# A change to a kernel

A Trainium2 kernel in Tile for eight cores. Each change is traced through the code before it is run; then its result is given, and at the end why.

## The inputs

From the reference program:

~~~python
kernel_name = 'mk_prb_d1_jaxref_r8_2254c7'
~~~

The reference program's inputs, by name, type and shape, before any split over the cores:

~~~text
L0_attn_x: bfloat16 [2, 1024, 512]
L0_attn_wq_a: bfloat16 [192, 512]
L0_attn_q_norm_w: bfloat16 [192]
L0_attn_wq_b: bfloat16 [6144, 192]
L0_attn_wkv_a: bfloat16 [128, 512]
L0_attn_kv_norm_w: bfloat16 [64]
L0_attn_wkv_b: bfloat16 [8192, 64]
L0_attn_wo: bfloat16 [512, 4096]
L0_ffn_w12: bfloat16 [1024, 512]
L0_ffn_b12: bfloat16 [1024]
L0_ffn_w3: bfloat16 [512, 512]
L0_ffn_b3: bfloat16 [512]
~~~

## The kernel

This version passes the check below.

~~~python
from collections import deque
import numpy as np
import ml_dtypes
import concourse.bass as bass
from concourse import mybir
BF = mybir.dt.bfloat16
F16 = mybir.dt.float16
F32 = mybir.dt.float32
AF = mybir.ActivationFunctionType
ALU = mybir.AluOpType
ET = mybir.EngineType
G8 = [list(range(8))]
C8 = ("core_a", "core_b", "hbm")
def input_shard_spec():
    return {
        "L0_attn_x": ("core_a", None, None),
        "L0_attn_wq_b": (C8, None),
        "L0_attn_wkv_b": (C8, None),
        "L0_attn_wo": (None, C8),
        "L0_ffn_w12": (C8, None),
        "L0_ffn_w3": (C8, None),
    }
def _tables():
    bf = ml_dtypes.bfloat16
    ident = np.eye(128, dtype=np.float32)
    perm = np.zeros((128, 128), np.float32)
    for hh in range(2):
        for i in range(32):
            for two in range(2):
                perm[hh * 64 + 2 * i + two, hh * 64 + two * 32 + i] = 1
    const = np.concatenate([ident, perm], axis=1).astype(bf)
    freqs = (1.0 / 10000.0 ** (np.arange(0, 64, 2, dtype=np.float32) / np.float32(64))).astype(np.float32)
    tabk = np.zeros((4, 128, 128), np.float32)
    tabq = np.zeros((4, 128, 512), np.float32)
    mask = np.zeros((4, 128, 128), np.float32)
    p = np.arange(128)
    for j in range(4):
        tok = 4 * np.arange(256) + j
        ang = (tok[None, :].astype(np.float32) * freqs[p % 32][:, None]).astype(np.float32)
        sign = np.where((p % 64) < 32, 1.0, -1.0)[:, None]
        tabq[j, :, 0:256] = np.cos(ang)
        tabq[j, :, 256:512] = np.sin(ang) * sign
        for i in range(2):
            t = (512 * i + 4 * p + j)[:, None].astype(np.float32)
            a = (t * freqs[None, :]).astype(np.float32)
            tabk[j, :, 32 * i:32 * i + 32] = np.cos(a)
            tabk[j, :, 64 + 32 * i:96 + 32 * i] = np.sin(a)
        key = 4 * (p % 32) + p // 32
        ok = (key[:, None] <= (4 * np.arange(32) + j)[None, :]).astype(np.float32)
        mask[j] = np.tile(ok, (1, 4))
    return const, tabk, tabq.astype(np.float16), mask.astype(bf)
def kernel(tc, ins, outs):
    nc = tc.nc
    out = outs[0]
    x = ins["L0_attn_x"]
    const_np, tabk_np, tabq_np, mask_np = _tables()
    const_d = nc.inline_tensor(const_np, name="const_tab")
    tabk_d = nc.inline_tensor(tabk_np, name="ropek_tab")
    tabq_d = nc.inline_tensor(tabq_np, name="ropeq_tab")
    mask_d = nc.inline_tensor(mask_np, name="mask_tab")
    with (
        tc.sbuf_pool(name="sb", bufs=1) as sb,
        tc.sbuf_pool(name="wk", bufs=2) as wk,
        tc.sbuf_pool(name="pt", bufs=6) as pt,
        tc.psum_pool(name="ps", bufs=1) as ps,
    ):
        def S_tile(shape, dt, name):
            return ps.tile(shape, dt, tag="S", bufs=3, name=name)
        def M_tile(shape, dt, name):
            return ps.tile(shape, dt, tag="M", bufs=2, name=name)
        W1all = sb.tile([96, 2, 8, 512], BF, name="W1all")
        kall = sb.tile([128, 8, 256], BF, name="kall")
        fall = sb.tile([128, 8, 768], BF, name="fall")
        oall = sb.tile([128, 2, 8, 512], BF, name="oall")
        og = sb.tile([128, 2, 8, 512], BF, name="og")
        def row(ap):
            return ap.rearrange("j p f -> p (j f)")
        cst = sb.tile([128, 256], BF, name="cst")
        wqn = sb.tile([128, 4, 192], BF, name="wqn")
        wkvb = sb.tile([128, 8, 64], BF, name="wkvb")
        wqp = sb.tile([128, 2, 192], BF, name="wqp")
        wkva = sb.tile([128, 512], BF, name="wkva")
        wqa = sb.tile([96, 2, 512], BF, name="wqa")
        w12 = sb.tile([128, 512], BF, name="w12")
        w3 = sb.tile([64, 512], BF, name="w3")
        xq = sb.tile([128, 2, 512], BF, name="xq")
        tabk = sb.tile([128, 128], F32, name="tabk")
        tabq = sb.tile([128, 512], F16, name="tabq")
        mask = sb.tile([128, 128], BF, name="mask")
        wo = sb.tile([128, 4, 512], BF, name="wo")
        kvw = sb.tile([128, 64], BF, name="kvw")
        b3 = sb.tile([128, 512], BF, name="b3")
        qnw_b = sb.tile([96, 2], BF, name="qnw_b")
        b12_b = sb.tile([128, 8], BF, name="b12_b")
        wqb = ins["L0_attn_wq_b"].rearrange("(h d) k -> d h k", h=4)
        man = tc.manual_schedule(engines={ET.PE, ET.Activation, ET.DVE, ET.Pool, ET.SP})
        col = tc.collective(replica_groups=G8, shared_outs=[W1all[:], kall[:], fall[:], oall[:], og[:]], sems=8, stream="w")
        ident, perm_p = cst[:, 0:128], cst[:, 128:256]
        mhalf = sb.tile([128, 4], F32, name="mhalf")
        Cv = sb.tile([128, 8, 65], BF, name="Cv")
        def rstd_of(dst, var, eps, mul, n):
            t = wk.tile([128, n], F32, tag="rs_t", name="rs_t")
            nc.vector.tensor_scalar(out=t[:], in0=var, scalar1=mul, scalar2=eps, op0=ALU.mult, op1=ALU.add)
            nc.gpsimd.tensor_tensor(out=dst, in0=t[:], in1=mhalf[:, 0:n], op=ALU.pow)
        with man, col as cc:
            j_sp = nc.sync.partition_id() % 4
            b_dve = nc.vector.partition_id() // 4
            nc.gpsimd.memset(mhalf[:], -0.5)
            nc.gpsimd.memset(Cv[:, :, 64:65], 1.0)
            xs = x[0].rearrange("(i p j) h -> p i j h", p=128, j=4)
            nc.scalar.dma_start(out=cst[:], in_=const_d[:, :])
            nc.scalar.dma_start(out=wkva[:], in_=ins["L0_attn_wkv_a"][:, :])
            nc.scalar.dma_start(out=wqn[:], in_=wqb[0:128])
            nc.sync.dma_start(out=xq[:], in_=xs[:, :, bass.ds(j_sp, 1), :].rearrange("p i j h -> p i (j h)"))
            nc.scalar.dma_start(out=wkvb[:], in_=ins["L0_attn_wkv_b"].rearrange("(h d) c -> d h c", d=128))
            for hh in range(2):
                nc.scalar.dma_start(out=wqp[64 * hh:64 * hh + 64], in_=wqb[128:192, hh::2, :])
            nc.sync.dma_start(out=tabk[:], in_=row(tabk_d[bass.ds(j_sp, 1), :, :]))
            nc.sync.dma_start(out=kvw[:], in_=ins["L0_attn_kv_norm_w"].rearrange("(o c) -> o c", o=1).to_broadcast([128, 64]))
            nc.sync.dma_start(out=wqa[:], in_=ins["L0_attn_wq_a"].rearrange("(k p) h -> p k h", p=96))
            nc.sync.dma_start(out=qnw_b[:], in_=ins["L0_attn_q_norm_w"].rearrange("(k p) -> p k", p=96))
            nc.sync.dma_start(out=tabq[:], in_=row(tabq_d[bass.ds(j_sp, 1), :, :]))
            nc.sync.dma_start(out=w12[:], in_=ins["L0_ffn_w12"][:, :])
            nc.sync.dma_start(out=w3[:], in_=ins["L0_ffn_w3"][:, :])
            nc.sync.dma_start(out=mask[:], in_=row(mask_d[bass.ds(j_sp, 1), :, :]))
            nc.sync.dma_start(out=wo[:], in_=ins["L0_attn_wo"].rearrange("(n p) d -> p n d", p=128))
            nc.sync.dma_start(out=b12_b[:], in_=ins["L0_ffn_b12"].rearrange("(r p) -> p r", p=128))
            nc.sync.dma_start(out=b3[:], in_=ins["L0_ffn_b3"].rearrange("(o c) -> o c", o=1).to_broadcast([128, 512]))
            s_w1, s_k, s_f, s_o, s_g = cc.sems[0:2], cc.sems[2], cc.sems[3], cc.sems[4:6], cc.sems[6:8]
            def send(dst, src, sem):
                inc = cc.remote_dma_broadcast_einops(dst, src, remote_sem=sem, repeat="R p f -> S p R f")
                cc.wait_inc(sem, inc, acquire=[dst])
            def bank(tag, shape, dt, name):
                return ps.tile(shape, dt, tag=tag, bufs=1, name=name)
            warm = sb.tile([128, 4], F32, name="warm")
            nc.scalar.activation(out=warm[:], in_=mhalf[:], func=AF.Exp)
            st = sb.tile([128, 2, 6], F32, name="st")
            mv = sb.tile([128, 2, 2], F32, name="mv")
            for i in range(2):
                nc.vector.bn_stats(out=st[:, i, :], in_=xq[:, i, :])
                nc.vector.bn_aggr(out=mv[:, i, :], in_=st[:, i, :])
            rs = sb.tile([128, 2], F32, name="rs")
            rstd_of(rs[:], mv[:, :, 1], 1e-5, 1.0, 2)
            xn = sb.tile([128, 2, 512], BF, name="xn")
            for i in range(2):
                nc.vector.tensor_scalar(out=xn[:, i, :], in0=xq[:, i, :], scalar1=mv[:, i, 0:1], scalar2=rs[:, i:i + 1],
                                        op0=ALU.subtract, op1=ALU.mult)
            wkvaT = sb.tile([128, 4, 128], BF, name="wkvaT")
            pst = S_tile([128, 4, 128], BF, "wkvaT_ps")
            for kc in range(4):
                nc.tensor.transpose(pst[:, kc, :], wkva[:, 128 * kc:128 * kc + 128], ident)
            nc.scalar.copy(out=wkvaT[:], in_=pst[:])
            W1 = sb.tile([96, 2, 2, 2, 128], BF, name="W1")
            qcps = S_tile([96, 2, 2, 2, 64], F32, "qc_ps")
            for p in range(2):
                for kh in range(2):
                    for hh in range(2):
                        h = 2 * p + hh
                        nc.tensor.matmul(qcps[:, p, kh, 1 - hh, :], wqn[:, h, 96 * kh:96 * kh + 96], wkvb[:, 2 * h, :],
                                         start=True, stop=True)
            peps = S_tile([96, 2, 2, 128], BF, "pe_ps")
            for p in range(2):
                for kh in range(2):
                    nc.tensor.transpose(peps[:, p, kh, :], wqp[:, p, 96 * kh:96 * kh + 96], perm_p)
            def w1_evict(p):
                nc.scalar.copy(out=W1[:, p, 0], in_=qcps[:, p].rearrange("a k h c -> a k (h c)"))
                nc.scalar.copy(out=W1[:, p, 1], in_=peps[:, p])
            def w1_send(p):
                send(W1all[:, p], W1[:, p].rearrange("a t k c -> a (t k c)"), s_w1[p])
            w1_evict(0)
            w1_send(0)
            xT = sb.tile([128, 4, 256], BF, name="xT")
            for i in range(2):
                pst = M_tile([128, 4, 128], BF, "xT_ps")
                for kc in range(4):
                    nc.tensor.transpose(pst[:, kc, :], xn[:, i, 128 * kc:128 * kc + 128], ident)
                if i == 0:
                    nc.scalar.copy(out=xT[:, :, 0:128], in_=pst[:])
                else:
                    nc.vector.tensor_copy(out=xT[:, :, 128:256], in_=pst[:])
            wqaT = sb.tile([128, 4, 192], BF, name="wqaT")
            pst = bank("acc", [128, 4, 192], BF, "wqaT_ps")
            for kc in range(4):
                for kh in range(2):
                    nc.tensor.transpose(pst[:, kc, 96 * kh:96 * kh + 96], wqa[:, kh, 128 * kc:128 * kc + 128], ident[0:96, 0:96])
            nc.scalar.copy(out=wqaT[:], in_=pst[:])
            kvps = bank("pv0", [128, 2, 128], F32, "kv_ps")
            for i in range(2):
                for kc in range(4):
                    nc.tensor.matmul(kvps[:, i, :], xT[:, kc, 128 * i:128 * i + 128], wkvaT[:, kc, :], start=kc == 0, stop=kc == 3)
            ssq = sb.tile([128, 2], F32, name="kssq")
            junk = sb.tile([128, 192], F32, name="junk")
            for i in range(2):
                nc.scalar.activation(out=junk[:, 0:64], in_=kvps[:, i, 0:64], func=AF.Square, accum_out=ssq[:, i:i + 1])
            kcat = sb.tile([128, 2, 128], BF, name="kcat")
            kpay = sb.tile([128, 256], BF, name="kpay")
            pe = kvps[:, :, 64:128].rearrange("p i (f two) -> p two i f", two=2)
            ck = tabk[:, 0:64].rearrange("p (i f) -> p i f", i=2)
            sk = tabk[:, 64:128].rearrange("p (i f) -> p i f", i=2)
            rt = sb.tile([128, 4, 2, 32], F32, name="rt")
            nc.vector.tensor_tensor(out=rt[:, 0], in0=pe[:, 0], in1=ck, op=ALU.mult)
            nc.vector.tensor_tensor(out=rt[:, 1], in0=pe[:, 1], in1=sk, op=ALU.mult)
            krs = sb.tile([128, 2], F32, name="krs")
            rstd_of(krs[:], ssq[:], 1e-6, 1.0 / 64, 2)
            nc.vector.tensor_tensor(out=rt[:, 2], in0=pe[:, 0], in1=sk, op=ALU.mult)
            nc.vector.tensor_tensor(out=rt[:, 3], in0=pe[:, 1], in1=ck, op=ALU.mult)
            nc.vector.tensor_tensor(out=kcat[:, :, 0:32], in0=rt[:, 0], in1=rt[:, 1], op=ALU.subtract)
            nc.vector.tensor_tensor(out=kcat[:, :, 32:64], in0=rt[:, 2], in1=rt[:, 3], op=ALU.add)
            kTps = S_tile([128, 256], BF, "kT_ps")
            for i in range(2):
                nc.vector.scalar_tensor_tensor(out=kcat[:, i, 64:128], in0=kvps[:, i, 0:64], scalar=krs[:, i:i + 1], in1=kvw[:],
                                               op0=ALU.mult, op1=ALU.mult)
            qaps = bank("pv1", [128, 2, 192], F32, "qa_ps")
            for i in range(2):
                for kc in range(4):
                    nc.tensor.matmul(qaps[:, i, :], xT[:, kc, 128 * i:128 * i + 128], wqaT[:, kc, :], start=kc == 0, stop=kc == 3)
            for i in range(2):
                nc.tensor.transpose(kTps[:, 128 * i:128 * i + 128], kcat[:, i, :], ident)
            nc.vector.tensor_copy(out=kpay[:], in_=kTps[:])
            send(kall[:], kpay[:], s_k)
            qssq = sb.tile([128, 2], F32, name="qssq")
            for i in range(2):
                nc.scalar.activation(out=junk[:], in_=qaps[:, i, :], func=AF.Square, accum_out=qssq[:, i:i + 1])
            w1_evict(1)
            qrs = sb.tile([128, 2], F32, name="qrs")
            rstd_of(qrs[:], qssq[:], 1e-6, 1.0 / 192, 2)
            w1_send(1)
            qan = sb.tile([128, 2, 192], BF, name="qan")
            for i in range(2):
                nc.vector.tensor_scalar(out=qan[:, i, :], in0=qaps[:, i, :], scalar1=qrs[:, i:i + 1], scalar2=None, op0=ALU.mult)
            qnw = sb.tile([96, 2], F32, name="qnw")
            nc.vector.tensor_copy(out=qnw[:], in_=qnw_b[:])
            qaT = sb.tile([96, 2, 256], BF, name="qaT")
            qTps = S_tile([96, 2, 256], BF, "qT_ps")
            fpay = sb.tile([128, 768], BF, name="fpay")
            pst = bank("acc", [128, 768], BF, "f_ps")
            for kc in range(4):
                nc.tensor.transpose(pst[:, 128 * kc:128 * kc + 128], w12[:, 128 * kc:128 * kc + 128], ident)
            for mc in range(4):
                nc.tensor.transpose(pst[:, 512 + 64 * mc:576 + 64 * mc], w3[:, 128 * mc:128 * mc + 128], ident[0:64, 0:64])
            nc.scalar.copy(out=fpay[:], in_=pst[:])
            for kh in range(2):
                for i in range(2):
                    nc.tensor.transpose(qTps[:, kh, 128 * i:128 * i + 128], qan[:, i, 96 * kh:96 * kh + 96], ident)
                nc.vector.tensor_scalar(out=qaT[:, kh, :], in0=qTps[:, kh, :], scalar1=qnw[:, kh:kh + 1], scalar2=None, op0=ALU.mult)
            QAs = [sb.tile([128, 8, 4, 32], BF, name=f"QA{s}") for s in range(4)]
            QBs = [sb.tile([128, 8, 4, 32], BF, name=f"QB{s}") for s in range(4)]
            cosq = tabq[:, 0:256].unsqueeze(1).to_broadcast([128, 2, 256])
            sinq = tabq[:, 256:512].unsqueeze(1).to_broadcast([128, 2, 256])
            def qproj(sp, half):
                p, u = sp // 2, sp % 2
                QA, QB = QAs[sp], QBs[sp]
                pss = []
                for ty in (1, 0):
                    pq = M_tile([128, 2, 256], F32, f"q{ty}_ps")
                    for rr in range(2):
                        r = 4 * u + 2 * half + rr
                        for kh in range(2):
                            nc.tensor.matmul(pq[:, rr, :], W1all[:, p, r, ty * 256 + kh * 128:ty * 256 + kh * 128 + 128],
                                             qaT[:, kh, :], start=kh == 0, stop=kh == 1)
                    pss.append(pq)
                pqpe, pqc = pss
                def qv(t, lo):
                    return t[lo:lo + 64, :, 2 * half:2 * half + 2, :].rearrange("p g h m -> p h g m")
                def sv(t, lo):
                    return t[lo:lo + 64].rearrange("p h (g m) -> p h g m", m=32)
                raw = wk.tile([128, 2, 256], BF, tag="raw", name="raw")
                t1 = wk.tile([128, 2, 256], BF, tag="t1", name="t1")
                t2 = wk.tile([128, 2, 256], BF, tag="t2", name="t2")
                nc.vector.tensor_copy(out=raw[:], in_=pqpe[:])
                for a in range(4):
                    b = a ^ 1
                    eng = nc.vector if a < 2 else nc.gpsimd
                    eng.tensor_tensor(out=t2[32 * a:32 * a + 32], in0=raw[32 * b:32 * b + 32], in1=sinq[32 * b:32 * b + 32], op=ALU.mult)
                nc.scalar.copy(out=qv(QB, 0), in_=sv(pqc, 0))
                nc.scalar.copy(out=qv(QA, 64), in_=sv(pqc, 64))
                nc.vector.tensor_tensor(out=t1[:], in0=raw[:], in1=cosq, op=ALU.mult)
                nc.vector.tensor_tensor(out=qv(QA, 0), in0=sv(t1, 0), in1=sv(t2, 0), op=ALU.add)
                nc.vector.tensor_tensor(out=qv(QB, 64), in0=sv(t1, 64), in1=sv(t2, 64), op=ALU.add)
            def send_f():
                send(fall[:], fpay[:], s_f)
            def send_o(p):
                send(oall[:, p], opay[:, p, :], s_o[p])
            send_f()
            qproj(0, 0)
            qproj(0, 1)
            KA = sb.tile([128, 8, 4, 32], BF, name="KA")
            KB = sb.tile([128, 8, 4, 32], BF, name="KB")
            def ksel(lo):
                return kall[lo:lo + 64, bass.ds(b_dve * 4, 4), :].rearrange("p j (k m) -> p j k m", m=32)
            def kdst(K, lo):
                return K[lo:lo + 64].rearrange("p k j m -> p j k m")
            nc.vector.tensor_copy(out=KA[:].rearrange("p k j m -> p j k m"),
                                  in_=kall[:, bass.ds(b_dve * 4, 4), :].rearrange("p j (k m) -> p j k m", m=32))
            nc.vector.tensor_copy(out=kdst(KB, 0), in_=ksel(64))
            nc.vector.tensor_copy(out=kdst(KB, 64), in_=ksel(0))
            KAf = KA[:].rearrange("p k j m -> p k (j m)")
            KBf = KB[:].rearrange("p k j m -> p k (j m)")
            cps = bank("acc", [128, 8, 64], BF, "c_ps")
            for k in range(8):
                nc.tensor.transpose(cps[:, k, :], KBf[0:64, k, :], ident[0:64, 0:64])
            nc.vector.tensor_copy(out=Cv[:, :, 0:64], in_=cps[:])
            woT = sb.tile([128, 4, 512], BF, name="woT")
            opay = sb.tile([128, 2, 512], BF, name="opay")
            def wo_trans(hp):
                pst = M_tile([128, 2, 512], BF, "wo_ps")
                for hh in range(2):
                    h = 2 * hp + hh
                    for nb in range(4):
                        nc.tensor.transpose(pst[:, hh, 128 * nb:128 * nb + 128], wo[:, nb, 128 * h:128 * h + 128], ident)
                nc.vector.tensor_copy(out=woT[:, 2 * hp:2 * hp + 2, :], in_=pst[:])
            def wo_absorb(p):
                pso = M_tile([128, 512], F32, "ov_ps")
                for hh in range(2):
                    h = 2 * p + hh
                    nc.tensor.matmul(pso[64 * hh:64 * hh + 64, :], wkvb[:, 2 * h + 1, :], woT[:, h, :], start=True, stop=True)
                nc.vector.tensor_copy(out=opay[:, p, :], in_=pso[:])
                send_o(p)
            b12 = sb.tile([128, 8], F32, name="b12")
            b12h = sb.tile([128, 8], F32, name="b12h")
            xb = sb.tile([128, 2, 512], F32, name="xb")
            x4 = sb.tile([128, 4, 256], BF, name="x4")
            osb = sb.tile([128, 2, 512], BF, name="osb")
            rall = sb.tile([128, 2, 8, 4], F32, name="rall")
            scale = 1.0 / float(np.sqrt(np.float32(192.0)))
            def small_prep():
                nc.gpsimd.tensor_copy(out=b12[:], in_=b12_b[:])
                nc.gpsimd.tensor_scalar(out=b12h[:], in0=b12_b[:], scalar1=0.5, scalar2=None, op0=ALU.mult)
                for i in range(2):
                    nc.gpsimd.tensor_tensor(out=xb[:, i, :], in0=xq[:, i, :], in1=b3[:], op=ALU.add)
            def ffn1(m):
                pf = M_tile([128, 2, 256], F32, "f12_ps")
                for t in range(2):
                    for kc in range(4):
                        nc.tensor.matmul(pf[:, t, :], fall[:, 4 * t + m, 128 * kc:128 * kc + 128], xT[:, kc, :],
                                         start=kc == 0, stop=kc == 3)
                th = wk.tile([128, 256], F32, tag="th", name="th")
                a = wk.tile([128, 256], F32, tag="fa", name="fa")
                v = wk.tile([128, 256], F32, tag="fv", name="fv")
                nc.scalar.activation(out=th[:], in_=pf[:, 0, :], func=AF.Tanh, scale=0.5, bias=b12h[:, m:m + 1])
                nc.vector.tensor_scalar(out=a[:], in0=pf[:, 0, :], scalar1=b12[:, m:m + 1], scalar2=0.5, op0=ALU.add, op1=ALU.mult)
                nc.vector.scalar_tensor_tensor(out=v[:], in0=pf[:, 1, :], scalar=b12[:, 4 + m:5 + m], in1=a[:], op0=ALU.add, op1=ALU.mult)
                nc.vector.scalar_tensor_tensor(out=x4[:, m, :], in0=th[:], scalar=1.0, in1=v[:], op0=ALU.add, op1=ALU.mult)
            accs = {}
            def ffn2(tb):
                accs[tb] = ps.tile([128, 512], F32, tag="acc", bufs=1, name=f"acc{tb}")
                for mc in range(4):
                    nc.tensor.matmul(accs[tb][:], x4[:, mc, 128 * tb:128 * tb + 128], fall[:, :, 512 + 64 * mc:576 + 64 * mc],
                                     start=mc == 0, stop=False, skip_group_check=True)
            OTs = {}
            def otrans(tb, sp, On):
                tp = M_tile([128, 4, 128], BF, "oT_ps")
                for g in range(4):
                    nc.tensor.transpose(tp[:, g, :], On[:, g, :], ident)
                OT = wk.tile([128, 4, 4, 32], BF, tag="OT", bufs=5, name="OT")
                nc.vector.tensor_copy(out=OT[:], in_=tp[:].rearrange("p g (h m) -> p h g m", h=4))
                OTs[tb, sp] = OT
            def oproj(tb, sp):
                p, u = sp // 2, sp % 2
                OT = OTs[tb, sp]
                for h in range(4):
                    nc.tensor.matmul(accs[tb][:], OT[:, h].rearrange("p g m -> p (g m)"), oall[:, p, 4 * u + h, :],
                                     start=False, stop=(sp == 3 and h == 3), skip_group_check=True)
            ov = out.rearrange("b (i p j) h -> i p b (j h)", p=128, j=4)
            def ship(tb):
                nc.vector.tensor_tensor(out=osb[:, tb, :], in0=accs[tb][:], in1=xb[:, tb, :], op=ALU.add)
                send(og[:, tb], osb[:, tb, :], s_g[tb])
                nc.sync.dma_start(out=ov[tb], in_=og[:, tb].rearrange("p (b j) f -> p b (j f)", b=2))
            def chunk_list(tb):
                o = 4 * tb
                ch = [[(s, o + g, o + g) for g in range(4)] for s in (0, 1)]
                for k in range(o):
                    ch += [[(s, k, o + g) for g in range(4)] for s in (0, 1)]
                for s in (0, 1):
                    ch.append([(s, o, o + 1), (s, o, o + 2), (s, o, o + 3), (s, o + 2, o + 3)])
                ch.append([(s, o + 1, o + g) for s in (0, 1) for g in (2, 3)])
                return ch
            steps, pvseq = [], []
            for tb in (1, 0):
                for sp in range(4):
                    ch = chunk_list(tb)
                    first = len(steps)
                    steps += [(tb, sp, c, ch[c]) for c in range(len(ch))]
                    pvseq += [first + c for c in range(2, len(ch))] + [first, first + 1]
            last_of = {}
            for k in pvseq:
                last_of[steps[k][0], steps[k][1]] = k
            Ptiles, pvt, fillers = {}, {}, deque()
            def emit_S(n):
                tb, sp, c, ch = steps[n]
                Q = (QAs[sp], QBs[sp])
                sps = S_tile([128, 512], F32, "s_ps")
                i = 0
                while i < 4:
                    e = i
                    while e < 3 and ch[e + 1][:2] == ch[i][:2] and ch[e + 1][2] == ch[e][2] + 1:
                        e += 1
                    s, k, g0 = ch[i]
                    w = e - i + 1
                    nc.tensor.matmul(sps[:, 128 * i:128 * (i + w)], (KAf, KBf)[s][:, k, :],
                                     Q[s][:, g0:g0 + w].rearrange("p g h m -> p (g h m)"), start=True, stop=True)
                    i = e + 1
                P = pt.tile([128, 4, 128], BF, tag="Pd" if c < 2 else "P", bufs=4 if c < 2 else 6, name="P")
                nc.scalar.activation(out=P[:].rearrange("p u f -> p (u f)"), in_=sps[:], func=AF.Exp, scale=scale)
                if c < 2:
                    nc.gpsimd.tensor_tensor(out=P[:], in0=P[:], in1=mask[:].unsqueeze(1).to_broadcast([128, 4, 128]), op=ALU.mult)
                Ptiles[n] = P
            def emit_PV(n):
                tb, sp, c, ch = steps[n]
                if (tb, sp) not in pvt:
                    pvt[tb, sp] = [ps.tile([128, 512], F32, tag=f"pv{s}", bufs=1, name=f"pv{s}") for s in range(2)]
                    pvt[tb, sp].append([0, 0])
                total = sum(1 for t in steps if t[0] == tb and t[1] == sp for (s, k, g) in t[3] if s == 0)
                P = Ptiles.pop(n)
                for i, (s, k, g) in enumerate(ch):
                    cnt = pvt[tb, sp][2]
                    gg = g % 4
                    nc.tensor.matmul(pvt[tb, sp][s][:, gg * 65:gg * 65 + 65], P[:, i, :], Cv[:, k, :],
                                     start=cnt[s] == 0, stop=cnt[s] == total - 1, skip_group_check=True)
                    cnt[s] += 1
                if n == last_of[tb, sp]:
                    On = wk.tile([128, 4, 128], BF, tag="On", name="On")
                    for s in range(2):
                        pvv = pvt[tb, sp][s][:, 0:260].rearrange("p (g c) -> p g c", c=65)
                        rv = rall[:, tb, 2 * sp + s, :]
                        nc.vector.reciprocal(out=rv, in_=pvv[:, :, 64])
                        nc.vector.tensor_tensor(out=On[:, :, 64 * s:64 * s + 64], in0=pvv[:, :, 0:64],
                                                in1=rv.unsqueeze(2).to_broadcast([128, 4, 64]), op=ALU.mult)
                    after_set(tb, sp, On)
            now = [0]
            def push(cost, fn, *args, at=0):
                fillers.append((at, cost, lambda: fn(*args)))
            def after_set(tb, sp, On):
                push(300, otrans, tb, sp, On, at=now[0] + 2)
                if tb == 1 and sp == 1:
                    push(1050, ffn2, 1)
                    push(1050, oproj, 1, 0)
                if tb == 1 and sp >= 1 or tb == 0:
                    push(1050, oproj, tb, sp, at=now[0] + 4)
                if sp == 3:
                    push(100, ship, tb, at=now[0] + 4)
                    if tb == 1:
                        push(1050, ffn2, 0)
            for sp in (1, 2, 3):
                push(1060, qproj, sp, 0)
                push(1060, qproj, sp, 1)
                if sp == 1:
                    push(530, wo_trans, 0)
                    push(530, wo_absorb, 0)
                    push(530, wo_trans, 1)
                    push(530, wo_absorb, 1)
                    push(0, small_prep)
            for m in range(4):
                push(1050, ffn1, m, at=14)
            credit = 0
            n_steps = len(steps)
            for i in range(n_steps + 4):
                now[0] = i
                if i < n_steps:
                    emit_S(i)
                if i >= 4:
                    emit_PV(pvseq[i - 4])
                credit = min(credit + 420, 900)
                while fillers and fillers[0][0] <= i and credit > 0:
                    _, cost, fn = fillers.popleft()
                    credit -= cost
                    fn()
            while fillers:
                fillers.popleft()[2]()
~~~

## The check

Each version is built for the chip and then run in the instruction-level simulator with its race detector on. The run must end, and the outputs must be finite and agree with the reference within bounds. A version can fail by a data race, a semaphore race, a deadlock, NaN or inf, wrong values, a read of memory that it has not written, or a refusal by the build. The simulator fills memory that was never written with NaN and refuses most reads of bytes that still belong to an earlier tile. Tile gives a tile its slot at its first write; tiles of one tag take their slots in the order in which the code first writes them, while other ready work may be reordered; a deadlock over slots is found when the kernel is built. The race detector takes semaphore waits and drains, with what follows from them, as order. Queue order serves between TensorE's matmuls and transposes, except in the row-tile case below; on another engine it does not order a compute instruction's write after an earlier compute instruction's read, whatever the distance. It also counts as data races, when nothing orders them, two engines on one PSUM bank and 32-partition quadrant, reads included; two matmuls from different row tiles of one tiling mode into one bank and quadrant; and two Pool instructions in which different Q7 cores both read or both write the same 16 partitions, the cores being counted from each operand's start partition. A wait on an engine's compute instruction covers its earlier compute instructions. Most reads of SBUF or PSUM bytes last written under another tensor's name are refused, padding included.

## Change 1, to the kernel above

~~~diff
--- before.py
+++ after.py
@@ -28,7 +28,9 @@
         for i in range(32):
             for two in range(2):
                 perm[hh * 64 + 2 * i + two, hh * 64 + two * 32 + i] = 1
-    const = np.concatenate([ident, perm], axis=1).astype(bf)
+    swap = np.zeros((128, 128), np.float32)
+    swap[np.arange(128) ^ 32, np.arange(128)] = 1
+    const = np.concatenate([ident, perm, swap], axis=1).astype(bf)
     freqs = (1.0 / 10000.0 ** (np.arange(0, 64, 2, dtype=np.float32) / np.float32(64))).astype(np.float32)
     tabk = np.zeros((4, 128, 128), np.float32)
     tabq = np.zeros((4, 128, 512), np.float32)
@@ -37,7 +39,7 @@
     for j in range(4):
         tok = 4 * np.arange(256) + j
         ang = (tok[None, :].astype(np.float32) * freqs[p % 32][:, None]).astype(np.float32)
-        sign = np.where((p % 64) < 32, 1.0, -1.0)[:, None]
+        sign = np.where((p % 64) < 32, -1.0, 1.0)[:, None]
         tabq[j, :, 0:256] = np.cos(ang)
         tabq[j, :, 256:512] = np.sin(ang) * sign
         for i in range(2):
@@ -75,10 +77,10 @@
         og = sb.tile([128, 2, 8, 512], BF, name="og")
         def row(ap):
             return ap.rearrange("j p f -> p (j f)")
-        cst = sb.tile([128, 256], BF, name="cst")
+        cst = sb.tile([128, 384], BF, name="cst")
         wqn = sb.tile([128, 4, 192], BF, name="wqn")
         wkvb = sb.tile([128, 8, 64], BF, name="wkvb")
-        wqp = sb.tile([128, 2, 192], BF, name="wqp")
+        wqp = sb.tile([64, 4, 192], BF, name="wqp")
         wkva = sb.tile([128, 512], BF, name="wkva")
         wqa = sb.tile([96, 2, 512], BF, name="wqa")
         w12 = sb.tile([128, 512], BF, name="w12")
@@ -95,17 +97,20 @@
         wqb = ins["L0_attn_wq_b"].rearrange("(h d) k -> d h k", h=4)
         man = tc.manual_schedule(engines={ET.PE, ET.Activation, ET.DVE, ET.Pool, ET.SP})
         col = tc.collective(replica_groups=G8, shared_outs=[W1all[:], kall[:], fall[:], oall[:], og[:]], sems=8, stream="w")
-        ident, perm_p = cst[:, 0:128], cst[:, 128:256]
-        mhalf = sb.tile([128, 4], F32, name="mhalf")
+        ident, perm_p, perm_s = cst[:, 0:128], cst[:, 128:256], cst[:, 256:384]
+        epsq = sb.tile([128, 2], F32, name="epsq")
+        wd = sb.tile([128, 512], BF, name="wd")
         Cv = sb.tile([128, 8, 65], BF, name="Cv")
         def rstd_of(dst, var, eps, mul, n):
             t = wk.tile([128, n], F32, tag="rs_t", name="rs_t")
-            nc.vector.tensor_scalar(out=t[:], in0=var, scalar1=mul, scalar2=eps, op0=ALU.mult, op1=ALU.add)
-            nc.gpsimd.tensor_tensor(out=dst, in0=t[:], in1=mhalf[:, 0:n], op=ALU.pow)
+            nc.scalar.activation(out=t[:], in_=var, func=AF.Ln, scale=mul, bias=epsq[:, eps:eps + 1])
+            nc.scalar.activation(out=dst, in_=t[:], func=AF.Exp, scale=-0.5)
         with man, col as cc:
             j_sp = nc.sync.partition_id() % 4
             b_dve = nc.vector.partition_id() // 4
-            nc.gpsimd.memset(mhalf[:], -0.5)
+            nc.gpsimd.memset(wd[:], 0.0)
+            nc.gpsimd.memset(epsq[:, 0:1], 1e-5)
+            nc.gpsimd.memset(epsq[:, 1:2], 1e-6)
             nc.gpsimd.memset(Cv[:, :, 64:65], 1.0)
             xs = x[0].rearrange("(i p j) h -> p i j h", p=128, j=4)
             nc.scalar.dma_start(out=cst[:], in_=const_d[:, :])
@@ -113,34 +118,40 @@
             nc.scalar.dma_start(out=wqn[:], in_=wqb[0:128])
             nc.sync.dma_start(out=xq[:], in_=xs[:, :, bass.ds(j_sp, 1), :].rearrange("p i j h -> p i (j h)"))
             nc.scalar.dma_start(out=wkvb[:], in_=ins["L0_attn_wkv_b"].rearrange("(h d) c -> d h c", d=128))
-            for hh in range(2):
-                nc.scalar.dma_start(out=wqp[64 * hh:64 * hh + 64], in_=wqb[128:192, hh::2, :])
+            nc.scalar.dma_start(out=wqa[:], in_=ins["L0_attn_wq_a"].rearrange("(k p) h -> p k h", p=96))
+            nc.scalar.dma_start(out=wqp[:], in_=wqb[128:192])
             nc.sync.dma_start(out=tabk[:], in_=row(tabk_d[bass.ds(j_sp, 1), :, :]))
             nc.sync.dma_start(out=kvw[:], in_=ins["L0_attn_kv_norm_w"].rearrange("(o c) -> o c", o=1).to_broadcast([128, 64]))
-            nc.sync.dma_start(out=wqa[:], in_=ins["L0_attn_wq_a"].rearrange("(k p) h -> p k h", p=96))
             nc.sync.dma_start(out=qnw_b[:], in_=ins["L0_attn_q_norm_w"].rearrange("(k p) -> p k", p=96))
             nc.sync.dma_start(out=tabq[:], in_=row(tabq_d[bass.ds(j_sp, 1), :, :]))
+            nc.sync.dma_start(out=mask[:], in_=row(mask_d[bass.ds(j_sp, 1), :, :]))
             nc.sync.dma_start(out=w12[:], in_=ins["L0_ffn_w12"][:, :])
             nc.sync.dma_start(out=w3[:], in_=ins["L0_ffn_w3"][:, :])
-            nc.sync.dma_start(out=mask[:], in_=row(mask_d[bass.ds(j_sp, 1), :, :]))
-            nc.sync.dma_start(out=wo[:], in_=ins["L0_attn_wo"].rearrange("(n p) d -> p n d", p=128))
-            nc.sync.dma_start(out=b12_b[:], in_=ins["L0_ffn_b12"].rearrange("(r p) -> p r", p=128))
-            nc.sync.dma_start(out=b3[:], in_=ins["L0_ffn_b3"].rearrange("(o c) -> o c", o=1).to_broadcast([128, 512]))
+            def late_loads():
+                nc.vector.tensor_copy(out=wo[0:1, 0, 0:1], in_=kpay[0:1, 0:1])
+                nc.sync.dma_start(out=wo[:], in_=ins["L0_attn_wo"].rearrange("(n p) d -> p n d", p=128))
+                nc.sync.dma_start(out=b12_b[:], in_=ins["L0_ffn_b12"].rearrange("(r p) -> p r", p=128))
+                nc.sync.dma_start(out=b3[:], in_=ins["L0_ffn_b3"].rearrange("(o c) -> o c", o=1).to_broadcast([128, 512]))
             s_w1, s_k, s_f, s_o, s_g = cc.sems[0:2], cc.sems[2], cc.sems[3], cc.sems[4:6], cc.sems[6:8]
             def send(dst, src, sem):
                 inc = cc.remote_dma_broadcast_einops(dst, src, remote_sem=sem, repeat="R p f -> S p R f")
                 cc.wait_inc(sem, inc, acquire=[dst])
             def bank(tag, shape, dt, name):
                 return ps.tile(shape, dt, tag=tag, bufs=1, name=name)
-            warm = sb.tile([128, 4], F32, name="warm")
-            nc.scalar.activation(out=warm[:], in_=mhalf[:], func=AF.Exp)
+            warm = sb.tile([128, 2], F32, name="warm")
+            nc.scalar.activation(out=warm[:], in_=epsq[:], func=AF.Ln)
+            wps = bank("pv1", [128, 512], F32, "wps")
+            def spin(n, w=512):
+                for _ in range(n):
+                    nc.tensor.matmul(wps[:, 0:w], wd[:, 0:128], wd[:, 0:w], start=True, stop=True)
+            spin(6)
             st = sb.tile([128, 2, 6], F32, name="st")
             mv = sb.tile([128, 2, 2], F32, name="mv")
             for i in range(2):
                 nc.vector.bn_stats(out=st[:, i, :], in_=xq[:, i, :])
                 nc.vector.bn_aggr(out=mv[:, i, :], in_=st[:, i, :])
             rs = sb.tile([128, 2], F32, name="rs")
-            rstd_of(rs[:], mv[:, :, 1], 1e-5, 1.0, 2)
+            rstd_of(rs[:], mv[:, :, 1], 0, 1.0, 2)
             xn = sb.tile([128, 2, 512], BF, name="xn")
             for i in range(2):
                 nc.vector.tensor_scalar(out=xn[:, i, :], in0=xq[:, i, :], scalar1=mv[:, i, 0:1], scalar2=rs[:, i:i + 1],
@@ -151,6 +162,9 @@
                 nc.tensor.transpose(pst[:, kc, :], wkva[:, 128 * kc:128 * kc + 128], ident)
             nc.scalar.copy(out=wkvaT[:], in_=pst[:])
             W1 = sb.tile([96, 2, 2, 2, 128], BF, name="W1")
+            spin(3)
+            wqaT = sb.tile([128, 4, 192], BF, name="wqaT")
+            pst = bank("acc", [128, 4, 192], BF, "wqaT_ps")
             qcps = S_tile([96, 2, 2, 2, 64], F32, "qc_ps")
             for p in range(2):
                 for kh in range(2):
@@ -158,33 +172,30 @@
                         h = 2 * p + hh
                         nc.tensor.matmul(qcps[:, p, kh, 1 - hh, :], wqn[:, h, 96 * kh:96 * kh + 96], wkvb[:, 2 * h, :],
                                          start=True, stop=True)
-            peps = S_tile([96, 2, 2, 128], BF, "pe_ps")
-            for p in range(2):
-                for kh in range(2):
-                    nc.tensor.transpose(peps[:, p, kh, :], wqp[:, p, 96 * kh:96 * kh + 96], perm_p)
-            def w1_evict(p):
-                nc.scalar.copy(out=W1[:, p, 0], in_=qcps[:, p].rearrange("a k h c -> a k (h c)"))
-                nc.scalar.copy(out=W1[:, p, 1], in_=peps[:, p])
-            def w1_send(p):
-                send(W1all[:, p], W1[:, p].rearrange("a t k c -> a (t k c)"), s_w1[p])
-            w1_evict(0)
-            w1_send(0)
-            xT = sb.tile([128, 4, 256], BF, name="xT")
-            for i in range(2):
-                pst = M_tile([128, 4, 128], BF, "xT_ps")
-                for kc in range(4):
-                    nc.tensor.transpose(pst[:, kc, :], xn[:, i, 128 * kc:128 * kc + 128], ident)
-                if i == 0:
-                    nc.scalar.copy(out=xT[:, :, 0:128], in_=pst[:])
-                else:
-                    nc.vector.tensor_copy(out=xT[:, :, 128:256], in_=pst[:])
-            wqaT = sb.tile([128, 4, 192], BF, name="wqaT")
-            pst = bank("acc", [128, 4, 192], BF, "wqaT_ps")
+            spin(2, 256)
             for kc in range(4):
                 for kh in range(2):
                     nc.tensor.transpose(pst[:, kc, 96 * kh:96 * kh + 96], wqa[:, kh, 128 * kc:128 * kc + 128], ident[0:96, 0:96])
-            nc.scalar.copy(out=wqaT[:], in_=pst[:])
+            peps = S_tile([96, 2, 2, 2, 64], BF, "pe_ps")
+            for h in range(4):
+                for kh in range(2):
+                    nc.tensor.transpose(peps[:, h // 2, kh, h % 2, :], wqp[:, h, 96 * kh:96 * kh + 96], perm_p[0:64, 0:64])
+            def w1_send(p):
+                send(W1all[:, p], W1[:, p].rearrange("a t k c -> a (t k c)"), s_w1[p])
+            xT = sb.tile([128, 4, 256], BF, name="xT")
+            for i in range(2):
+                px = M_tile([128, 4, 128], BF, "xT_ps")
+                for kc in range(4):
+                    nc.tensor.transpose(px[:, kc, :], xn[:, i, 128 * kc:128 * kc + 128], ident)
+                if i == 0:
+                    nc.scalar.copy(out=xT[:, :, 0:128], in_=px[:])
+                else:
+                    nc.vector.tensor_copy(out=xT[:, :, 128:256], in_=px[:])
+            nc.scalar.copy(out=W1[:, :, 0].rearrange("a p k c -> a p (k c)"), in_=qcps[:].rearrange("a p k h c -> a p (k h c)"))
+            nc.vector.tensor_copy(out=W1[:, 0, 1], in_=peps[:, 0].rearrange("a k h c -> a k (h c)"))
+            w1_send(0)
             kvps = bank("pv0", [128, 2, 128], F32, "kv_ps")
+            spin(2)
             for i in range(2):
                 for kc in range(4):
                     nc.tensor.matmul(kvps[:, i, :], xT[:, kc, 128 * i:128 * i + 128], wkvaT[:, kc, :], start=kc == 0, stop=kc == 3)
@@ -201,7 +212,7 @@
             nc.vector.tensor_tensor(out=rt[:, 0], in0=pe[:, 0], in1=ck, op=ALU.mult)
             nc.vector.tensor_tensor(out=rt[:, 1], in0=pe[:, 1], in1=sk, op=ALU.mult)
             krs = sb.tile([128, 2], F32, name="krs")
-            rstd_of(krs[:], ssq[:], 1e-6, 1.0 / 64, 2)
+            rstd_of(krs[:], ssq[:], 1, 1.0 / 64, 2)
             nc.vector.tensor_tensor(out=rt[:, 2], in0=pe[:, 0], in1=sk, op=ALU.mult)
             nc.vector.tensor_tensor(out=rt[:, 3], in0=pe[:, 1], in1=ck, op=ALU.mult)
             nc.vector.tensor_tensor(out=kcat[:, :, 0:32], in0=rt[:, 0], in1=rt[:, 1], op=ALU.subtract)
@@ -210,39 +221,44 @@
             for i in range(2):
                 nc.vector.scalar_tensor_tensor(out=kcat[:, i, 64:128], in0=kvps[:, i, 0:64], scalar=krs[:, i:i + 1], in1=kvw[:],
                                                op0=ALU.mult, op1=ALU.mult)
-            qaps = bank("pv1", [128, 2, 192], F32, "qa_ps")
+            nc.scalar.copy(out=wqaT[:], in_=pst[:])
+            qaps = S_tile([128, 2, 192], F32, "qa_ps")
             for i in range(2):
                 for kc in range(4):
                     nc.tensor.matmul(qaps[:, i, :], xT[:, kc, 128 * i:128 * i + 128], wqaT[:, kc, :], start=kc == 0, stop=kc == 3)
+            spin(1)
             for i in range(2):
                 nc.tensor.transpose(kTps[:, 128 * i:128 * i + 128], kcat[:, i, :], ident)
             nc.vector.tensor_copy(out=kpay[:], in_=kTps[:])
             send(kall[:], kpay[:], s_k)
+            late_loads()
+            nc.vector.tensor_copy(out=W1[:, 1, 1], in_=peps[:, 1].rearrange("a k h c -> a k (h c)"))
+            w1_send(1)
             qssq = sb.tile([128, 2], F32, name="qssq")
             for i in range(2):
                 nc.scalar.activation(out=junk[:], in_=qaps[:, i, :], func=AF.Square, accum_out=qssq[:, i:i + 1])
-            w1_evict(1)
             qrs = sb.tile([128, 2], F32, name="qrs")
-            rstd_of(qrs[:], qssq[:], 1e-6, 1.0 / 192, 2)
-            w1_send(1)
+            rstd_of(qrs[:], qssq[:], 1, 1.0 / 192, 2)
             qan = sb.tile([128, 2, 192], BF, name="qan")
-            for i in range(2):
-                nc.vector.tensor_scalar(out=qan[:, i, :], in0=qaps[:, i, :], scalar1=qrs[:, i:i + 1], scalar2=None, op0=ALU.mult)
+            nc.vector.tensor_scalar(out=qan[:, 0, :], in0=qaps[:, 0, :], scalar1=qrs[:, 0:1], scalar2=None, op0=ALU.mult)
+            nc.scalar.activation(out=qan[:, 1, :], in_=qaps[:, 1, :], func=AF.Copy, scale=qrs[:, 1:2])
             qnw = sb.tile([96, 2], F32, name="qnw")
             nc.vector.tensor_copy(out=qnw[:], in_=qnw_b[:])
             qaT = sb.tile([96, 2, 256], BF, name="qaT")
-            qTps = S_tile([96, 2, 256], BF, "qT_ps")
             fpay = sb.tile([128, 768], BF, name="fpay")
             pst = bank("acc", [128, 768], BF, "f_ps")
             for kc in range(4):
                 nc.tensor.transpose(pst[:, 128 * kc:128 * kc + 128], w12[:, 128 * kc:128 * kc + 128], ident)
             for mc in range(4):
                 nc.tensor.transpose(pst[:, 512 + 64 * mc:576 + 64 * mc], w3[:, 128 * mc:128 * mc + 128], ident[0:64, 0:64])
-            nc.scalar.copy(out=fpay[:], in_=pst[:])
+            qTps = [S_tile([96, 256], BF, f"qT_ps{kh}") for kh in range(2)]
             for kh in range(2):
                 for i in range(2):
-                    nc.tensor.transpose(qTps[:, kh, 128 * i:128 * i + 128], qan[:, i, 96 * kh:96 * kh + 96], ident)
-                nc.vector.tensor_scalar(out=qaT[:, kh, :], in0=qTps[:, kh, :], scalar1=qnw[:, kh:kh + 1], scalar2=None, op0=ALU.mult)
+                    nc.tensor.transpose(qTps[kh][:, 128 * i:128 * i + 128], qan[:, i, 96 * kh:96 * kh + 96], ident)
+            spin(2)
+            nc.vector.tensor_scalar(out=qaT[:, 0, :], in0=qTps[0][:], scalar1=qnw[:, 0:1], scalar2=None, op0=ALU.mult)
+            nc.scalar.activation(out=qaT[:, 1, :], in_=qTps[1][:], func=AF.Copy, scale=qnw[:, 1:2])
+            nc.scalar.copy(out=fpay[:], in_=pst[:])
             QAs = [sb.tile([128, 8, 4, 32], BF, name=f"QA{s}") for s in range(4)]
             QBs = [sb.tile([128, 8, 4, 32], BF, name=f"QB{s}") for s in range(4)]
             cosq = tabq[:, 0:256].unsqueeze(1).to_broadcast([128, 2, 256])
@@ -264,19 +280,44 @@
                     return t[lo:lo + 64, :, 2 * half:2 * half + 2, :].rearrange("p g h m -> p h g m")
                 def sv(t, lo):
                     return t[lo:lo + 64].rearrange("p h (g m) -> p h g m", m=32)
-                raw = wk.tile([128, 2, 256], BF, tag="raw", name="raw")
-                t1 = wk.tile([128, 2, 256], BF, tag="t1", name="t1")
-                t2 = wk.tile([128, 2, 256], BF, tag="t2", name="t2")
-                nc.vector.tensor_copy(out=raw[:], in_=pqpe[:])
-                for a in range(4):
-                    b = a ^ 1
-                    eng = nc.vector if a < 2 else nc.gpsimd
-                    eng.tensor_tensor(out=t2[32 * a:32 * a + 32], in0=raw[32 * b:32 * b + 32], in1=sinq[32 * b:32 * b + 32], op=ALU.mult)
+                raw = wk.tile([128, 2, 256], BF, tag="raw", bufs=6, name="raw")
+                t1 = wk.tile([128, 2, 256], BF, tag="t1", bufs=6, name="t1")
+                if sp == 0:
+                    swp = ps.tile([128, 2, 256], F32, tag=("pv0", "acc")[half], bufs=1, name="sw_ps")
+                    nc.scalar.copy(out=raw[:], in_=pqpe[:])
+                    nc.tensor.matmul(swp[:].rearrange("p r f -> p (r f)"), perm_s, raw[:].rearrange("p r f -> p (r f)"), start=True, stop=True)
+                else:
+                    swp = wk.tile([128, 2, 256], BF, tag="swp", bufs=6, name="swp")
+                    nc.vector.tensor_copy(out=raw[:], in_=pqpe[:])
+                    for a in range(4):
+                        b = a ^ 1
+                        nc.sync.dma_start(out=swp[32 * a:32 * a + 32], in_=raw[32 * b:32 * b + 32])
+                nc.vector.tensor_tensor(out=t1[:], in0=raw[:], in1=cosq, op=ALU.mult)
                 nc.scalar.copy(out=qv(QB, 0), in_=sv(pqc, 0))
                 nc.scalar.copy(out=qv(QA, 64), in_=sv(pqc, 64))
-                nc.vector.tensor_tensor(out=t1[:], in0=raw[:], in1=cosq, op=ALU.mult)
-                nc.vector.tensor_tensor(out=qv(QA, 0), in0=sv(t1, 0), in1=sv(t2, 0), op=ALU.add)
-                nc.vector.tensor_tensor(out=qv(QB, 64), in0=sv(t1, 64), in1=sv(t2, 64), op=ALU.add)
+                def finish():
+                    unfinished.discard((sp, half))
+                    t2 = wk.tile([128, 2, 256], BF, tag="t2", name="t2")
+                    nc.vector.tensor_tensor(out=t2[:], in0=swp[:], in1=sinq, op=ALU.mult)
+                    nc.vector.tensor_tensor(out=qv(QA, 0), in0=sv(t1, 0), in1=sv(t2, 0), op=ALU.add)
+                    nc.vector.tensor_tensor(out=qv(QB, 64), in0=sv(t1, 64), in1=sv(t2, 64), op=ALU.add)
+                if sp == 0:
+                    finish()
+                else:
+                    push(0, finish, at=now[0] + 7)
+                    unfinished.add((sp, half))
+            fillers = deque()
+            now = [0]
+            unfinished = set()
+            def push(cost, fn, *args, at=0):
+                fillers.append((at, cost, lambda: fn(*args), fn.__name__ in ("ffn2", "oproj", "ship")))
+            def next_filler(step):
+                blocked = False
+                for f in fillers:
+                    if f[0] <= step and not (f[3] and blocked):
+                        return f
+                    blocked = blocked or f[3]
+                return None
             def send_f():
                 send(fall[:], fpay[:], s_f)
             def send_o(p):
@@ -317,7 +358,7 @@
                 nc.vector.tensor_copy(out=opay[:, p, :], in_=pso[:])
                 send_o(p)
             b12 = sb.tile([128, 8], F32, name="b12")
-            b12h = sb.tile([128, 8], F32, name="b12h")
+            b12n = sb.tile([128, 8], F32, name="b12n")
             xb = sb.tile([128, 2, 512], F32, name="xb")
             x4 = sb.tile([128, 4, 256], BF, name="x4")
             osb = sb.tile([128, 2, 512], BF, name="osb")
@@ -325,7 +366,7 @@
             scale = 1.0 / float(np.sqrt(np.float32(192.0)))
             def small_prep():
                 nc.gpsimd.tensor_copy(out=b12[:], in_=b12_b[:])
-                nc.gpsimd.tensor_scalar(out=b12h[:], in0=b12_b[:], scalar1=0.5, scalar2=None, op0=ALU.mult)
+                nc.gpsimd.tensor_scalar(out=b12n[:], in0=b12_b[:], scalar1=-1.0, scalar2=None, op0=ALU.mult)
                 for i in range(2):
                     nc.gpsimd.tensor_tensor(out=xb[:, i, :], in0=xq[:, i, :], in1=b3[:], op=ALU.add)
             def ffn1(m):
@@ -334,13 +375,13 @@
                     for kc in range(4):
                         nc.tensor.matmul(pf[:, t, :], fall[:, 4 * t + m, 128 * kc:128 * kc + 128], xT[:, kc, :],
                                          start=kc == 0, stop=kc == 3)
-                th = wk.tile([128, 256], F32, tag="th", name="th")
+                e = wk.tile([128, 256], F32, tag="fe", name="fe")
                 a = wk.tile([128, 256], F32, tag="fa", name="fa")
-                v = wk.tile([128, 256], F32, tag="fv", name="fv")
-                nc.scalar.activation(out=th[:], in_=pf[:, 0, :], func=AF.Tanh, scale=0.5, bias=b12h[:, m:m + 1])
-                nc.vector.tensor_scalar(out=a[:], in0=pf[:, 0, :], scalar1=b12[:, m:m + 1], scalar2=0.5, op0=ALU.add, op1=ALU.mult)
-                nc.vector.scalar_tensor_tensor(out=v[:], in0=pf[:, 1, :], scalar=b12[:, 4 + m:5 + m], in1=a[:], op0=ALU.add, op1=ALU.mult)
-                nc.vector.scalar_tensor_tensor(out=x4[:, m, :], in0=th[:], scalar=1.0, in1=v[:], op0=ALU.add, op1=ALU.mult)
+                nc.scalar.activation(out=e[:], in_=pf[:, 0, :], func=AF.Exp, scale=-1.0, bias=b12n[:, m:m + 1])
+                nc.vector.tensor_scalar(out=e[:], in0=e[:], scalar1=1e30, scalar2=1.0, op0=ALU.min, op1=ALU.add)
+                nc.vector.reciprocal(out=e[:], in_=e[:])
+                nc.vector.scalar_tensor_tensor(out=a[:], in0=pf[:, 0, :], scalar=b12[:, m:m + 1], in1=e[:], op0=ALU.add, op1=ALU.mult)
+                nc.vector.scalar_tensor_tensor(out=x4[:, m, :], in0=pf[:, 1, :], scalar=b12[:, 4 + m:5 + m], in1=a[:], op0=ALU.add, op1=ALU.mult)
             accs = {}
             def ffn2(tb):
                 accs[tb] = ps.tile([128, 512], F32, tag="acc", bufs=1, name=f"acc{tb}")
@@ -385,7 +426,7 @@
             last_of = {}
             for k in pvseq:
                 last_of[steps[k][0], steps[k][1]] = k
-            Ptiles, pvt, fillers = {}, {}, deque()
+            Ptiles, pvt = {}, {}
             def emit_S(n):
                 tb, sp, c, ch = steps[n]
                 Q = (QAs[sp], QBs[sp])
@@ -427,9 +468,6 @@
                         nc.vector.tensor_tensor(out=On[:, :, 64 * s:64 * s + 64], in0=pvv[:, :, 0:64],
                                                 in1=rv.unsqueeze(2).to_broadcast([128, 4, 64]), op=ALU.mult)
                     after_set(tb, sp, On)
-            now = [0]
-            def push(cost, fn, *args, at=0):
-                fillers.append((at, cost, lambda: fn(*args)))
             def after_set(tb, sp, On):
                 push(300, otrans, tb, sp, On, at=now[0] + 2)
                 if tb == 1 and sp == 1:
@@ -457,13 +495,19 @@
             for i in range(n_steps + 4):
                 now[0] = i
                 if i < n_steps:
+                    assert not any(q[0] == steps[i][1] for q in unfinished)
                     emit_S(i)
                 if i >= 4:
                     emit_PV(pvseq[i - 4])
                 credit = min(credit + 420, 900)
-                while fillers and fillers[0][0] <= i and credit > 0:
-                    _, cost, fn = fillers.popleft()
-                    credit -= cost
-                    fn()
+                while True:
+                    f = next_filler(i)
+                    if f is None or (f[1] > 0 and credit <= 0):
+                        f = next((f for f in fillers if f[1] == 0 and f[0] <= i), None)
+                    if f is None:
+                        break
+                    fillers.remove(f)
+                    credit -= f[1]
+                    f[2]()
             while fillers:
                 fillers.popleft()[2]()
~~~

### Trace

1. Hunks in order.
- `const` gains `swap`; `cst` becomes [128, 384]; the sign of the `tabq` sine half flips.
- `wqp` becomes [64, 4, 192] from one DMA. `mhalf` gives way to `epsq` and `wd`.
- `rstd_of` moves to Ln then Exp on ScalarE, with `eps` now a column index.
- `wqa` loads on the ACT queue, `mask` earlier on SP; `wo`, `b12_b`, `b3` go into `late_loads`.
- `spin` writes `wps` (tag pv1). `wqaT_ps` stays on acc but is filled earlier; `qa_ps` moves from pv1 to S; `peps` is five-dimensional; `qTps` is two S tiles.
- W1 eviction is split between ScalarE and VectorE, as are `qan` and `qaT`.
- `qproj` swaps through `perm_s` (sp 0, banks pv0/acc) or four SP DMAs (others), with a deferred `finish`.
- `next_filler` replaces the popleft queue. `ffn1` uses Exp and reciprocal.

2. Rotary sign. Before, `t2[a] = raw[b]*sinq[b]` with sign + where b%64 < 32. Now `t2 = swp*sinq`, with `swp[a] = raw[b]` and the sign read at a. For a = 0 the source is block 1, formerly −1; the new table gives −1 at p%64 < 32. For a = 1 both give +1. The angle depends on p%32 only. In the matmul form, `swap[p ^ 32, p] = 1` makes out[m] = raw[m^32], the same exchange. Values agree.

3. `wqp`. Formerly rows 64·hh held `wqb[128:192, hh::2]`, so index p was head 2p+hh. Now `peps[:, h // 2, kh, h % 2, :]` takes head h, giving the same p and hh. `perm` is block diagonal with equal blocks, so `perm_p[0:64, 0:64]` is right; operands are [64, 96] and [64, 64], output [96, 64]. All eight read rows 0–63, one row tile. Inner runs are 64 bf16, even and aligned, as the Trainium skill's PSUM page requires of 2-byte transposes.

4. rsqrt. exp(−0.5·ln(mul·var + eps)) equals the former power. `epsq[:, 0:1]` is 1e-5 for the layer norm, column 1 is 1e-6 for the others; the calls pass 0, 1, 1. Both columns are memset before `warm` reads them, and ln of positive numbers is finite. No use of `mhalf` remains.

5. PSUM slots. Banks: S 3, M 2, acc, pv0, pv1 make 8. S first writes are: wkvaT, qc, pe, then `qa_ps` (before kT, though kT's `tile()` call is earlier), kT, qT0, qT1, scores.
- qa needs the wkvaT copy, early on ScalarE.
- kT needs the `W1[:, :, 0]` copy, ahead of the Squares.
- qT0 needs a free slot, kT's, released by VectorE's `kpay` copy, itself fed by kT earlier on PE.
- qT1 takes pe's slot, released by VectorE's `W1[:, 1, 1]` copy, which comes ahead of its `qan` read and so before those transposes anyway.

No cycle appears.

6. Other banks. acc: wqaT, f, swp of half 1, cps, accs[1], accs[0]. The `wqaT` copy comes before qa on ScalarE and does not wait on qa. The `fpay` copy comes before any `raw` copy. cps waits for the t2 multiply of half 1, called at once by `finish()` when sp is 0. pv0: kv, swp of half 0, PV. pv1: `wps`, whose last spin is before `qproj`, then PV. Spins write a bank nobody reads, from `wd`, which Pool memsets first. These chains run forward.

7. Could two engines meet on a bank? For `qan`, `qaps` is read by VectorE for i = 0 and ScalarE for i = 1. Tile serializes same-bank pairs of two engines within one tensor, and `qTps` is split over two banks. In `ffn1`, VectorE's first read of `pf` needs `e`, which ScalarE's read produces. `swp` has one PE writer and one VectorE reader. Closed.

8. PE order in `qproj(0, ·)`: four matmuls each for pe and c, then the `perm_s` matmul waits for ScalarE's `raw` copy. That copy needs only `pqpe`. Half 1's M tiles need the `raw` copy and the two `pqc` copies, which wait on nothing later. No hang.

9. Names. `push`, `now`, `fillers`, `unfinished` are bound before `qproj(0, 0)`. `finish` holds its own sp, half, swp and t1. The later duplicates are deleted, and `Ptiles, pvt = {}, {}` no longer rebinds `fillers`.

10. Scheduler by hand, sets of 13 steps (tb 1) and 5 (tb 0), 72 steps.
- i=0: credit 420, qproj(1,0) leaves −640; the zero-cost path runs small_prep. i=2: qproj(1,1), −860.
- i=5 to 8: the four wo fillers; finish(1,0) at 7, finish(1,1) at 9. Step 13 is the first sp 1 score: ready.
- i=10, 12: qproj(2,·), finishes at 17 and 19, before step 26. i=15, 17: qproj(3,·), finishes at 22 and 24, before 39.
- ffn1 at 20, 22, 25, 27.

The assert never fires, and no score reads an unwritten QA or QB.

11. Does a skipped entry reach an accumulator early? Set (1,1) ends at i=29. At i=30 otrans(1,0) runs, then ffn2(1), after all ffn1. At 33 otrans(1,1), 34 oproj(1,0), 36 oproj(1,1). On set (1,3), pushed at 55, the unready oproj at 59 sets `blocked`, so ffn2(0) stays behind. At 59 oproj(1,3) runs; at 60 ship(1), then ffn2(0). tb 0: otrans(0,0) 63, oproj 64. The last set closes at i=75; its entries drain in list order. Tag On has 2 slots: On(1,2) at 42 follows otrans(1,0) at 30.

12. raw, t1 and swp have 6 slots; at most a few halves are unfinished at once. Growth is about 14 KiB (raw +4, t1 +4, swp +6), plus roughly 2 KiB of `wd`, `wqp` and `cst`, less 2 KiB for the dropped `fv`; small beside 208 KiB.

13. `late_loads`: VectorE writes one element of `wo` from `kpay`, then the SP DMA overwrites it. The write pair is tracked, so the DMA waits; `kpay` does not depend on SP loads behind it. small_prep emitted at i=0 makes Pool wait for `b3`, which depends on nothing from Pool after that point. The swap DMAs sit later on SP and, for data, wait only on `raw`. Each swp reader in `finish` waits for all four DMAs, through Tile's semaphores.

14. Operands. `swp` in PSUM is the only PSUM input of its `tensor_tensor`; SBUF pairs start in the same quadrant. `AF.Copy` with a [P,1] scale: the Trainium skill's ScalarE page lets scale be a per-partition pointer, with bias left immediate. W1 views are [96, 2, 256] on both sides and [96, 2, 128] on both sides.

15. `ffn1`: e = exp(−x−b), capped at 1e30, plus 1, inverted, is the sigmoid; times (x+b) and (pf1+b2) gives the former product. The former 0.5·(1+tanh) is the same function. For ordinary activations Exp stays finite.

16. Sends keep their order (w1 0, k, w1 1, f, o), semaphores and shapes; `W1[:, 1]` is complete before its send. How the collective places its waits is not printed, but no count changes.

17. No fault was found. The riskiest new access is the deferred read of `swp` and `t1` into QA and QB; the traced finishes at 7, 9, 17, 19, 22, 24 beat steps 13, 26, 39, and the assert guards them. The forecast is a pass; the remaining doubt is a builder rule on the new ScalarE forms or an overlooked slot order.

Verdict before the run: it passes the check (chance of passing: 82 in 100).

### Result

The version passed the check.

## Why change 1 passed

A near version deadlocked:

~~~text
concourse.bass_interp.DeadlockException: Deadlock detected!
Tile acc0_1201 (needed by I-1202, InstMatmult from kernel.py::378) is waiting for a slot of tag 'acc' of pool 'ps' (bufs=1); all of that tag's slots are held by acc1_934.
If the tiles on a line above must be live at the same time, raise bufs= for their tag or give some of them another tag.
Core 0, ins I-1203, InstMatmult from kernel.py::378 deadlocked waiting for instruction I-1202, InstMatmult from kernel.py::378 to start in instruction I-1203
Core 0, ins I-1204, InstMatmult from kernel.py::378 deadlocked waiting for instruction I-1203, InstMatmult from kernel.py::378 to start in instruction I-1204
[cut]
~~~

From that version to this one (the hunks that bear on the fault; 2 others are left out):

~~~diff
--- before.py
+++ after.py
@@ -305,8 +306,17 @@
                 else:
                     push(0, finish, at=now[0] + 7)
+                    unfinished.add((sp, half))
             fillers = deque()
             now = [0]
+            unfinished = set()
             def push(cost, fn, *args, at=0):
-                fillers.append((at, cost, lambda: fn(*args)))
+                fillers.append((at, cost, lambda: fn(*args), fn.__name__ in ("ffn2", "oproj", "ship")))
+            def next_filler(step):
+                blocked = False
+                for f in fillers:
+                    if f[0] <= step and not (f[3] and blocked):
+                        return f
+                    blocked = blocked or f[3]
+                return None
             def send_f():
                 send(fall[:], fpay[:], s_f)
@@ -485,10 +496,13 @@
                 now[0] = i
                 if i < n_steps:
+                    assert not any(q[0] == steps[i][1] for q in unfinished)
                     emit_S(i)
                 if i >= 4:
                     emit_PV(pvseq[i - 4])
                 credit = min(credit + 420, 900)
-                while credit > 0:
-                    f = next((f for f in fillers if f[0] <= i), None)
+                while True:
+                    f = next_filler(i)
+                    if f is None or (f[1] > 0 and credit <= 0):
+                        f = next((f for f in fillers if f[1] == 0 and f[0] <= i), None)
                     if f is None:
                         break
~~~

The easiest place to break is the single `acc` bank, which `acc1` and `acc0` share through `ps.tile([128, 512], F32, tag="acc", bufs=1, name=f"acc{tb}")`. `acc1` must see its last `oproj` and the read in `ship(1)` before `ffn2(0)` first writes `acc0`, because the tag has one slot, which `acc1` holds until its last access, and the PE takes its matmuls in code order.

The line that keeps this is `if f[0] <= step and not (f[3] and blocked):`. An `ffn2`, `oproj` or `ship` that is not yet due sets `blocked`, and later entries of those three kinds are passed over.

The near version took `next((f for f in fillers if f[0] <= i), None)`. After set (1,3), `oproj(1,3)` and `ship(1)` carry `at=now[0] + 4`, while `ffn2(0)` carries `at=0`. So `ffn2(0)` was emitted first, with `acc1` still owed matmuls and its reader. The message fits: `acc0_1201` waits for a slot of tag `acc` held by `acc1_934`, and the matmuls after I-1202 wait in PE order. The message is cut before it names `acc1`'s remaining matmuls, but the code places them: set (1,3) closes at step 55 with credit at its cap of 900, so `ffn2(0)` comes out there, while `oproj(1,3)` is not due before 59 and sits behind it on the PE.

The rule comes from the message, the code and the check's text: one slot, first writes in code order.

On a chip. No chip run of this version is shown, and a pass in the simulator leaves that open.

The trace in hindsight. The forecast was right. Step 11 decided it: the unready `oproj` sets `blocked`, so `ffn2(0)` stays behind `ship(1)`.

Step 10, "qproj(1,0) leaves −640": credit 420 less 1060 is −640, as said. Step 10, "i=2: qproj(1,1), −860": −640+840=200, less 1060 is −860, as said.

Step 12, "less 2 KiB for the dropped `fv`": `fv` was 2 slots of 1 KiB, so 2 KiB, but `th` was replaced by `fe`, so that figure holds.

Step 6, "Other banks. acc: wqaT, f, swp of half 1, cps, accs[1], accs[0]", holds.

Step 17's doubts about ScalarE forms and slot order are settled for the simulator. Step 16 rested on unprinted placement of collective waits.

To carry over. When a filler queue stops being strictly first-in-first-out, check that entries sharing a one-slot PSUM tag still come out with the old tile's last write and read before the new tile's first write, including entries with different `at` times.
